# A change to a kernel

A Trainium2 kernel in raw Bass. Each change is traced through the code before it is run; then its result is given, and at the end why.

## The inputs

From the reference program:

~~~python
kernel_name = 'mk_flamingo_gated_d4_seqx_r4_63bc36'
~~~

The reference program's inputs, by name, type and shape:

~~~text
x: float32 [4, 1024, 256]
ctx_1024: float32 [4, 77, 256]
mask_BxSxS2_ik1: int32 [4, 1024, 77]
g_xattn: float32 [4]
g_ffn: float32 [4]
L0_xattn_Wq: float32 [256, 256]
L0_xattn_bq: float32 [256]
L0_xattn_Wk: float32 [256, 256]
L0_xattn_bk: float32 [256]
L0_xattn_Wv: float32 [256, 256]
L0_xattn_bv: float32 [256]
L0_xattn_Wo: float32 [256, 256]
L0_xattn_bo: float32 [256]
L0_ffn_prototypes: float32 [32, 256]
L0_ffn_B: float32 [32, 16, 256]
L0_ffn_A: float32 [32, 256, 16]
L0_ffn_bias: float32 [32, 256]
L0_ffn_temp: float32 []
L1_xattn_w_kv: float32 [256, 2048]
L1_xattn_w_q: float32 [256, 1024]
L1_xattn_w_out1: float32 [1024, 256]
L1_xattn_w_out2: float32 [256, 256]
L1_xattn_gamma: float32 [256]
L1_ffn_w_gate: float32 [1024, 256]
L1_ffn_w_up: float32 [1024, 256]
L1_ffn_w_down: float32 [256, 1024]
L2_xattn_Wk1: float32 [16, 256, 16]
L2_xattn_Wv1: float32 [16, 256, 16]
L2_xattn_Wq1: float32 [16, 256, 16]
L2_xattn_Wo1: float32 [256, 256]
L2_xattn_bo1: float32 [256]
L2_xattn_Wk2: float32 [16, 256, 16]
L2_xattn_Wv2: float32 [16, 256, 16]
L2_xattn_Wq2: float32 [16, 256, 16]
L2_xattn_Wo2: float32 [256, 256]
L2_xattn_bo2: float32 [256]
L2_xattn_Wf: float32 [256, 256]
L2_xattn_bf: float32 [256]
L2_xattn_g1: float32 [256]
L2_xattn_b1: float32 [256]
L2_xattn_g2: float32 [256]
L2_xattn_b2: float32 [256]
L2_xattn_g3: float32 [256]
L2_xattn_b3: float32 [256]
L2_ffn_router_indices: int32 [512, 2]
L2_ffn_routing_weights: float32 [512, 8]
L2_ffn_gate_up_proj: float32 [8, 256, 512]
L2_ffn_gate_up_proj_bias: float32 [8, 512]
L2_ffn_down_proj: float32 [8, 256, 256]
L2_ffn_down_proj_bias: float32 [8, 256]
L3_xattn_Wq: float32 [256, 256]
L3_xattn_bq: float32 [256]
L3_xattn_Wk: float32 [256, 256]
L3_xattn_bk: float32 [256]
L3_xattn_Wv: float32 [256, 256]
L3_xattn_bv: float32 [256]
L3_ffn_gate_kernel: float32 [256, 8]
L3_ffn_w0_kernel: float32 [8, 256, 512]
L3_ffn_w1_kernel: float32 [8, 256, 512]
L3_ffn_wo_kernel: float32 [8, 512, 256]
~~~

## The kernel

This version passes the check below. Parts that the changes do not touch are left out, as marked.

~~~python
from contextlib import ExitStack
import concourse.bass as bass
from concourse import mybir
import numpy as np
P = 128
D = 256
KD = D // P
B, S = 4, 1024
T = B * S // P
TB = S // P
CH = 4
CT = CH * P
NC = 77
H = 16
HH = 8
HK = HH * NC
BK = HK // 2
KCH = -(-HK // P)
KLAST = HK - (KCH - 1) * P
UN = 2 * CH
PBUF = 4
# ... lines 22 to 28 left out
VEC = ["L0_xattn_bo", "L1_xattn_gamma", "L2_xattn_bo1", "L2_xattn_bo2", "L2_xattn_bf",
       "L2_xattn_g1", "L2_xattn_b1", "L2_xattn_g2", "L2_xattn_b2", "L2_xattn_g3", "L2_xattn_b3", "L3_xattn_bv"]
WEIGHTS = {"L0": ["L0_Wq", "L0_Wk", "L0_Wv", "L0_Wo"],
# ... lines 32 to 39 left out
COL = ["L0_xattn_bq", "L0_xattn_bk", "L0_xattn_bv", "L3_xattn_bq", "L3_xattn_bk"]
class Count:
    def __init__(self, sem, start=0):
        self.sem, self.base, self.k = sem, start, 0
# ... lines 44 to 48 left out
class Chip:
    def __init__(self, nc, ctx):
        self.nc, self.ctx = nc, ctx
    def keep(self, name, shape, dt=F32):
        return self.ctx.enter_context(self.nc.sbuf_tensor(name, shape, dt))
# ... lines 54 to 62 left out
    def load(self, sp, names, dram):
        for name in names:
            sp.dma_start(self.w[name], dram[name]).then_inc(self.w_in[name], 16)
    def settle(self, eng):
        eng.sem_inc(self.settled[str(eng.engine)], 1)
    def col(self, name):
        n = COL.index(name)
        return self.cols[:, 2 * n:2 * n + 2]
    def vec(self, name):
        n = VEC.index(name)
# ... lines 73 to 79 stand in the diff
    with ExitStack() as ctx:
        raw_gates = ctx.enter_context(nc.sbuf_tensor("raw_gates", [P, 2 * B], F32))
        gates_in = ctx.enter_context(nc.semaphore("gates_in"))
        zeroed = ctx.enter_context(nc.semaphore("zeroed"))
# ... lines 84 to 104 stand in the diff
            nc.gpsimd.memset(chip.neghalf[:], -0.5)
            nc.gpsimd.memset(chip.half[:], 0.5)
            nc.gpsimd.memset(chip.ones[:], 1.0)
            pool.wait_ge(zeroed, 1)
            nc.gpsimd.affine_select(out=chip.ident[:], in_=chip.ident[:], compare_op=ALU.not_equal, fill=1.0,
# ... lines 110 to 138 left out
def context_stage(chip, dram, kind):
# ... lines 140 to 146 left out
    with ExitStack() as ctx:
        def sb(name, shape, dt=F32):
            return ctx.enter_context(nc.sbuf_tensor(f"{kind}_{name}", shape, dt))
        def sem(name):
            return ctx.enter_context(nc.semaphore(f"{kind}_{name}"))
        S_ps = [ctx.enter_context(nc.psum_tensor(f"{kind}_scores{i}", [P, 2, 512], F32)) for i in range(2)]
        T_ps = ctx.enter_context(nc.psum_tensor(f"{kind}_turned", [P, 1024], F32))
        R_ps = [ctx.enter_context(nc.psum_tensor(f"{kind}_ring{i}", [P, 512], F32)) for i in range(2)]
        ctx_rep = sb("ctx_rep", [P, KD, HK])
        xn = sb("xn", [P, CH, D])
        xT = sb("xT", [P, 2 if fold else 1, KD, CT])
        prob = sb("prob", [P, PBUF, HK])
        probT = sb("probT", [P, 2, 2, KCH, CT])
# ... lines 160 to 193 left out
        rep_done, rep_free = sem("rep_done"), sem("rep_free")
        blocks_done = sem("blocks_done")
        pairs_done = sem("pairs_done")
        stats_done, rstd_done, xn_done, xn_free = sem("stats_done"), sem("rstd_done"), sem("xn_done"), sem("xn_free")
        ring_full, ring_free = sem("ring_full"), sem("ring_free")
        s_full = sem("s_full")
        shifted, exp_done, inv_done, p_done = sem("shifted"), sem("exp_done"), sem("inv_done"), sem("p_done")
        t_full, t_free = sem("t_full"), sem("t_free")
# ... lines 202 to 210 left out
        def rows(c):
            return P if c < KCH - 1 else KLAST
        at = {}
# ... lines 214 to 230 left out
        def _(pe):
            ring = Count(ring_full)
            stepfree = Count(ring_free)
            def bank():
                pe.wait_ge(ring_free, stepfree.up())
                return R_ps[(stepfree.k - 1) % 2]
# ... lines 237 to 385 left out
        def _(act):
# ... lines 387 to 389 left out
            def filled():
                act.wait_ge(ring_full, full.up())
                return R_ps[(full.k - 1) % 2]
# ... lines 393 to 474 left out
        def _(dve):
# ... lines 476 to 484 left out
            first = step.k
            PER = {"L0": 51, "L1": 36, "L2": 32}[kind]
# ... lines 487 to 596 left out
        def _(pool):
# ... lines 598 to 608 left out
            first = step.k
            PER = {"L0": 6, "L1": 6, "L2": 0}[kind]
            BEFORE = 0 if kind == "L2" else 1
            def batch(b, more):
# ... lines 613 to 633 left out
                def out(j, piece):
# ... lines 635 to 642 left out
                    if kind == "L0":
                        pool.wait_ge(ring_free, AHEAD + b * RINGS + 2 + at["res", j, more])
# ... lines 645 to 664 left out
        if kind == "L2":
            @block.sync
            def _(sp):
                sp.sem_inc(x_done, 1)
                def load(g):
                    sp.wait_ge(xn_free, g + 1)
                    chip.settle(sp)
                    sp.dma_start(xn[:], dram["a"][:, bass.ds(g * CH, CH), :]).then_inc(xn_done, 16)
                def batch(b, more):
# ... lines 674 to 676 left out
                    for j in range(2):
                        sp.wait_ge(ring_free, AHEAD + b * RINGS + 2 + at["res", j, more])
# ... lines 679 to 687 left out
def attend_stage(chip, dram, kind):
# ... lines 689 to 692 left out
    masked = normed = kind == "L0"
    G, UNITS = T // CH, 2 * T
    BIG = -1e30
    with ExitStack() as ctx:
        def sb(name, shape, dt=F32):
            return ctx.enter_context(nc.sbuf_tensor(f"{kind}_{name}", shape, dt))
        def sem(name):
            return ctx.enter_context(nc.semaphore(f"{kind}_{name}"))
        S_ps = [ctx.enter_context(nc.psum_tensor(f"{kind}_scores{i}", [P, 2, 512], F32)) for i in range(2)]
        T_ps = ctx.enter_context(nc.psum_tensor(f"{kind}_turned", [P, 1024], F32))
        R_ps = [ctx.enter_context(nc.psum_tensor(f"{kind}_ring{i}", [P, 512], F32)) for i in range(2)]
# ... lines 704 to 712 stand in the diff
            stat, mv, rs, ve = sb("stat", [P, 2, CH, 6]), sb("mv", [P, 2, CH, 2]), sb("rs", [P, 2, CH]), sb("ve", [P, 2, CH])
            nm, nb = sb("nm", [P, 2, CH]), sb("nb", [P, 2, CH])
            gvec = sb("gvec", [P, D])
# ... lines 716 to 722 stand in the diff
        s_full, shifted, exp_done, inv_done, p_done = sem("s_full"), sem("shifted"), sem("exp_done"), sem("inv_done"), sem("p_done")
        t_full, t_free = sem("t_full"), sem("t_free")
# ... lines 725 to 739 stand in the diff
                if b:
                    sp.wait_ge(masks_done, b)
# ... lines 742 to 764 stand in the diff
                sp.wait_ge(stored, 16 * G)
        @block.tensor
        def _(pe):
            if masked:
                pe.wait_ge(chip.loaded, N_LOADED)
            for name in WEIGHTS[kind]:
                pe.wait_ge(chip.w_in[name], 16)
            def bank(fill):
                pe.wait_ge(ring_free, fill + 1)
# ... lines 774 to 814 stand in the diff
                            pe.wait_ge(masks_done, b + 1)
                pe.wait_ge(shifted, U + 1)
                if masked:
                    for a in range(2):
                        nc.tensor.matmul(S_ps[U % 2][:, a, 0:BK], identb[:], wide(maskb[:, b % 2, g % 2 * CH + i, :].unsqueeze(1), [P, 4, NC]),
                                         start=True, stop=False)
                for a in range(2):
                    mm = nc.tensor.matmul(S_ps[U % 2][:, a, 0:BK], qT[64 * a:64 * a + 64, g % 2, hf, i * P:(i + 1) * P],
                                          kblk[64 * a:64 * a + 64, b % 2, hf, :, :].rearrange("p h k -> p (h k)"), start=not masked, stop=True)
                mm.then_inc(s_full, 1)
# ... lines 825 to 858 stand in the diff
            for s in range(UNITS + UN):
# ... lines 860 to 862 left out
                if g + 1 < G:
# ... lines 864 to 867 left out
                if g >= 1:
# ... lines 869 to 872 left out
                    if u == 6:
                        combine(g - 1, 1)
# ... lines 875 to 901 stand in the diff
                    nc.scalar.activation(qT[:, g % 2, m, :], o[:], ACT.Copy).then_inc(ring_free, 1)
            def exp(U):
                act.wait_ge(shifted, U + 3)
                nc.scalar.activation(prob[:, U % PBUF, :], prob[:, U % PBUF, :], ACT.Exp, scale=scale).then_inc(exp_done, 1)
            def turn(U):
                g, u = divmod(U, UN)
                i, hf = u // 2, u % 2
                act.wait_ge(t_full, U + 1)
# ... lines 910 to 922 stand in the diff
                    nc.scalar.activation(res[:, i, :], o[:, 0:D], ACT.Identity, scale=gate).then_inc(ring_free, 1)
                else:
                    if g and i == 0:
                        act.wait_ge(stored, 16 * g)
                    nc.scalar.activation(res[:, i, :], o[:, 0:D], ACT.Copy).then_inc(ring_free, 1)
            def normalise(g, i):
                j = g % 2
# ... lines 930 to 939 stand in the diff
            for i in range(CH if normed else 0):
# ... lines 941 to 943 left out
            for s in range(UNITS + UN):
# ... lines 945 to 952 left out
                if g >= 1:
# ... lines 954 to 957 left out
                    if u == 6:
                        combine(g - 1, 1)
# ... lines 960 to 965 stand in the diff
                    turn(s - LAG)
        @block.vector
        def _(dve):
# ... lines 969 to 972 left out
            def stats(g, half):
# ... lines 974 to 976 left out
                if half:
                    link(ins)
                    chip.settle(dve)
# ... lines 980 to 996 stand in the diff
                ins.then_inc(blocks_done, 1)
# ... lines 998 to 1000 left out
            def unit(U):
                dve.wait_ge(s_full, U + 1)
                s = S_ps[U % 2][:, :, 0:BK].rearrange("p a (h k) -> p a h k", k=NC)
                m = mx[:, U % 2, :].rearrange("p (a h) -> p a h", a=2)
                link(nc.vector.tensor_reduce(m, s, AX.X, ALU.max))
                if U >= PBUF:
                    dve.wait_ge(t_full, U - PBUF + 1)
                nc.vector.tensor_tensor(prob[:, U % PBUF, :].rearrange("p (a h k) -> p a h k", a=2, k=NC), s,
                                        wide(m.unsqueeze(3), [P, 2, 4, NC]), ALU.subtract).then_inc(shifted, 1)
            def total(U):
                dve.wait_ge(exp_done, U + 1)
                link(nc.vector.tensor_reduce(sm[:, U % 4, :], prob[:, U % PBUF, :].rearrange("p (h k) -> p h k", k=NC), AX.X, ALU.add))
                nc.vector.reciprocal(rc[:, U % 4, :], sm[:, U % 4, :]).then_inc(inv_done, 1)
            if masked:
                dve.wait_ge(chip.loaded, N_LOADED)
            for g in range(2 if normed else 0):
# ... lines 1017 to 1025 stand in the diff
                g, u = divmod(s, UN)
                if s < UNITS:
# ... lines 1028 to 1030 left out
                if normed and g + 2 < G:
                    if g == 0 and u == 0:
                        dve.wait_ge(chip.followed, N_FOLLOWED)
                    if u < 2:
                        stats(g + 2, u)
                if g + 2 < G and u == 4:
                    if g % 2:
                        blocks((g + 1) // 2)
                    elif masked:
                        masks(g // 2 + 1)
        @block.gpsimd
        def _(pool):
# ... lines 1043 to 1046 left out
            def rstd(g):
                j = g % 2
                pool.wait_ge(stats_done, g + 1)
                chip.settle(pool)
                link(nc.gpsimd.tensor_scalar(ve[:, j, :], mv[:, j, :, 1], 1e-5, None, ALU.add))
# ... lines 1052 to 1057 stand in the diff
                                        prob[:, U % PBUF, :].rearrange("p (h k) -> p h k", k=NC),
# ... lines 1059 to 1075 stand in the diff
            replicate()
            if normed:
# ... lines 1078 to 1089 stand in the diff
                    if g >= 2 and u < 3:
                        update(g - 2, u + 1)
def pipelined(eng, phases, n=T, unroll=2, ring=2, order=None):
    order = order or range(len(phases))
    depth = len(phases) - 1
    lead = depth + ring + (-depth - ring) % unroll
    def step(s, static):
        for k in order:
# ... lines 1098 to 1113 left out
class Links:
    def __init__(self, eng, sem, per, n=T, start=0, order=None):
        self.eng, self.sem, self.per, self.n, self.start = eng, sem, per, n, start
        self.order = list(order or range(len(per)))
# ... lines 1118 to 1122 left out
    def __call__(self, ins):
        self.k += 1
        ins.then_inc(self.sem, 1)
        self.eng.wait_ge(self.sem, self.value + self.k)
# ... lines 1127 to 1130 left out
def experts_stage(chip, dram):
    nc, w = chip.nc, chip.w
    NE, R = 32, 512
    RK = R // P
    gate = chip.gates[:, B:B + 1]
    with ExitStack() as ctx:
        def sb(name, shape, dt=F32):
            return ctx.enter_context(nc.sbuf_tensor(f"L0F_{name}", shape, dt))
        def sem(name):
            return ctx.enter_context(nc.semaphore(f"L0F_{name}"))
# ... lines 1141 to 1146 left out
        xn, xT = sb("xn", [P, 2, D]), sb("xT", [P, 2, KD, P])
# ... lines 1148 to 1153 left out
        G, Gb = sb("G", [P, 2, NE]), sb("Gb", [P, 2, NE])
# ... lines 1155 to 1157 left out
        s = {n: sem(n) for n in names}
        block = ctx.enter_context(nc.Block())
# ... lines 1160 to 1165 stand in the diff
                pe.wait_ge(chip.w_in[name], 16)
            pe.wait_ge(s["pre"], 1)
# ... lines 1168 to 1186 left out
            def turn_h(t, p):
# ... lines 1188 to 1193 left out
                nc.tensor.transpose(gT_ps[:, 0:P], G[:, p, :], chip.ident[:]).then_inc(s["gT_full"], 1)
# ... lines 1195 to 1204 left out
        def _(act):
            for n in ("xT_free", "d_free", "hT_free", "gT_free", "o_free"):
                act.sem_inc(s[n], 1)
            def copy_x(t, p):
# ... lines 1209 to 1212 left out
                nc.scalar.activation(xT[:, p, :, :].rearrange("p k t -> p (k t)"), xT_ps[:, 0:D], ACT.Copy).then_inc(s["xT_free"], 1)
            def distance(t, p):
                act.wait_ge(s["d_full"], t + 1)
                act.wait_ge(s["G_done"], t + 1)
                nc.scalar.activation(dist[:, p, :], d_ps[:, 0:NE], ACT.Copy, scale=2.0).then_inc(s["d_free"], 1)
# ... lines 1218 to 1220 left out
            def copy_h(t, p):
                act.wait_ge(s["hT_full"], t + 1)
                nc.scalar.activation(hT[:, p, :, :].rearrange("p k t -> p (k t)"), hT_ps[:], ACT.Copy).then_inc(s["hT_free"], 1)
                act.wait_ge(s["gT_full"], t + 1)
                nc.scalar.activation(gT[:, p, :], gT_ps[:, 0:P], ACT.Copy).then_inc(s["gT_free"], 1)
# ... lines 1226 to 1319 left out
def ternary_stage(chip, dram):
# ... lines 1321 to 1325 left out
    with ExitStack() as ctx:
        def sb(name, shape, dt=F32):
            return ctx.enter_context(nc.sbuf_tensor(f"L1F_{name}", shape, dt))
        def sem(name):
            return ctx.enter_context(nc.semaphore(f"L1F_{name}"))
# ... lines 1331 to 1340 left out
        xn, xq, xqb, xT = sb("xn", [P, 2, D]), sb("xq", [P, 2, D]), sb("xqb", [P, 2, D], BF16), sb("xT", [P, 2, KD, P], BF16)
# ... lines 1342 to 1350 left out
        order = ("gate", "up", "down")
# ... lines 1352 to 1535 left out
def routed_stage(chip, dram):
    nc = chip.nc
    E, F, SEQ = 8, 256, 512
    NT = SEQ // P
    N = NT * E
    gate = chip.gates[:, B + 2:B + 3]
    with ExitStack() as ctx:
        def sb(name, shape, dt=F32):
            return ctx.enter_context(nc.sbuf_tensor(f"L2F_{name}", shape, dt))
# ... lines 1545 to 1553 left out
        xn, xT = sb("xn", [P, NT, D]), sb("xT", [P, NT, KD, P])
# ... lines 1555 to 1562 left out
        def _(sp):
# ... lines 1564 to 1566 left out
            for e in range(E):
                cols = slice(e * 2 * F, (e + 1) * 2 * F)
# ... lines 1569 to 1694 left out
def single_stage(chip, dram):
    nc, w = chip.nc, chip.w
    NCP = 80
    gate = chip.gates[:, 3:4]
    with ExitStack() as ctx:
        def sb(name, shape, dt=F32):
            return ctx.enter_context(nc.sbuf_tensor(f"L3_{name}", shape, dt))
# ... lines 1702 to 1707 left out
        xn, xT = sb("xn", [P, 2, D]), sb("xT", [P, 2, KD, P])
# ... lines 1709 to 1714 left out
        NU = 8
# ... lines 1716 to 1760 left out
            def values(t, q):
                pe.wait_ge(s["pT_free"], t + 2)
                pe.wait_ge(s["o_free"], t + 4)
                nc.tensor.matmul(o_ps[:, 0:D], pT[:, q % 2, :], v[:].rearrange("k b d -> k (b d)")[:, bass.ds((t - q) * (D // NU), D)],
                                 start=True, stop=True).then_inc(s["o_full"], 1)
# ... lines 1766 to 1854 left out
def self_stage(chip, dram):
# ... lines 1856 to 1861 left out
    QUADS = H // 4
    VC = HD + 1
    STEPS = [(0, kt) for kt in range(TB // 2)] + [(1, kt) for kt in range(TB)]
    NS = len(STEPS)
    PEAKS = [(i, hs) for i in range(TB) for hs in (((0, 1), (2, 3)) if i < TB // 2 else ((0,), (1,), (2,), (3,)))]
    NP = len(PEAKS)
    SHARE = ((0, 0, 0, 2, 7, 5, 4, 3, 3, 0, 0, 0), (3, 2, 1, 2, 4, 4, 3, 3, 2, 0, 0, 0))
    TURN_AT = 9
    with ExitStack() as ctx:
        def sb(name, shape, dt=F32):
            return ctx.enter_context(nc.sbuf_tensor(f"L2S_{name}", shape, dt))
# ... lines 1873 to 1880 left out
        xT = sb("xT", [P, KD, S])
# ... lines 1882 to 1967 left out
            def load(b, q, which, cols, sem):
                t = {"q": q6, "k": k6}[which]
                chip.settle(sp)
                src = dram["parts"][bass.ds(b * 2 + (0 if which == "q" else 1), 1)]
                for slot, n, p in ((0, 3, 0), (3, 2, 0 if which == "q" else 1), (5, 1, 0 if which == "q" else 2)):
                    sp.dma_start(t[slot * HD:(slot + n) * HD, q % 2, :, cols],
                                 src[:, q, p:p + n, :, :, cols].rearrange("o p d h s -> (o p d) h s")).then_inc(sem, 16)
# ... lines 1975 to 2124 left out
                def values(q, st):
                    c, kt = STEPS[st]
                    step = (QUADS * b + q) * NS + st
                    last = 3 if c == 0 else TB - 1
                    pe.wait_ge(s["exp_done"], 4 * step + 4 + 2)
                    if kt == 0:
                        pe.wait_ge(s["o_copied"], 2 * (QUADS * b + q) + c + 1)
                    lo = low(st)
                    for j in range(4):
                        h = 4 * q + j
                        mm = nc.tensor.matmul(o_ps[32 * j:32 * j + 32, lo:512], v[:, kt, h * VC:h * VC + 32], pT[:, st % 2, j, lo:512],
                                              start=(kt == 0), stop=(kt == last))
                    mm.then_inc(s["pv_done"], 1)
# ... lines 2138 to 2225 left out
        def _(dve):
# ... lines 2227 to 2235 left out
            PER = 2 + QUADS + 2 * QUADS + 5
# ... lines 2237 to 2321 left out
        def _(pool):
# ... lines 2323 to 2332 left out
            PER = 6
# ... lines 2334 to 2372 left out
def mixture_stage(chip, dram):
    nc = chip.nc
    E, F = 8, 512
    FK = F // P
    BLOCKS = T * P * 2 // P + E - 1
    REGION = T * P + P
    NJ = BLOCKS + 1
    RING = 8
    gate = chip.gates[:, B + 3:B + 4]
    with ExitStack() as outer:
        def keep(name, shape, dt=F32):
            return outer.enter_context(nc.sbuf_tensor(f"L3F_{name}", shape, dt))
# ... lines 2385 to 2389 left out
        route_tokens(chip, dram, dict(E=E, F=F, NJ=NJ, REGION=REGION, BLOCKS=BLOCKS, RING=RING, w0=w0, w1=w1, wo=wo, where=where,
                                      share=share, table=table, weights_in=weights_in))
        clear_semaphores(nc)
        expert_blocks(chip, dram, dict(E=E, F=F, FK=FK, NJ=NJ, REGION=REGION, BLOCKS=BLOCKS, w0=w0, w1=w1, wo=wo, table=table,
                                       weights_in=weights_in))
        clear_semaphores(nc)
        combine_results(chip, dram, where, share, gate)
def route_tokens(chip, dram, a):
    nc = chip.nc
    E, F, NJ, REGION, RING = a["E"], a["F"], a["NJ"], a["REGION"], a["RING"]
    where, share, table, weights_in = a["where"], a["share"], a["table"], a["weights_in"]
    with ExitStack() as ctx:
        def sb(name, shape, dt=F32):
            return ctx.enter_context(nc.sbuf_tensor(f"L3R_{name}", shape, dt))
# ... lines 2404 to 2408 left out
        wg, before = sb("wg", [P, KD, E]), sb("before", [P, P])
        regions, steps, jota, seen = sb("regions", [P, E]), sb("steps", [P, T]), sb("jota", [1, NJ]), sb("seen", [P, 2, E])
        stat, mv, ve, rs = sb("stat", [P, 2, 6]), sb("mv", [P, 2, 2]), sb("ve", [P, 2]), sb("rs", [P, 2])
        xn, xT = sb("xn", [P, RING, D]), sb("xT", [P, 2, KD, P])
# ... lines 2413 to 2417 left out
        rows, experts, closer, hots = sb("rows", [P, 2 * T]), sb("experts", [P, 2 * T]), sb("closer", [P, E]), sb("hots", [P, 2 * T, E])
# ... lines 2419 to 2426 left out
        def _(sp):
# ... lines 2428 to 2437 left out
            for e in range(E):
                end = sp.value_load(table[0:1, 2 * NJ + e:2 * NJ + e + 1], min_val=e * REGION, max_val=e * REGION + T * P)
# ... lines 2440 to 2597 left out
def expert_blocks(chip, dram, a):
    nc = chip.nc
    E, F, FK, NJ, REGION, BLOCKS = a["E"], a["F"], a["FK"], a["NJ"], a["REGION"], a["BLOCKS"]
    w0, w1, wo, table = a["w0"], a["w1"], a["wo"], a["table"]
    with ExitStack() as ctx:
        def sb(name, shape, dt=F32):
            return ctx.enter_context(nc.sbuf_tensor(f"L3B_{name}", shape, dt))
# ... lines 2605 to 2609 left out
        xb, xT, y = sb("xb", [P, 2, D]), sb("xT", [P, 2, KD, P]), sb("y", [P, 2, D])
# ... lines 2611 to 2618 left out
        def _(sp):
            def load(j, q):
                if not (isinstance(j, int) and j < 2):
                    sp.wait_ge(s["xT_full"], j - 1)
                    chip.settle(sp)
                row = sp.value_load(table[0:1, bass.ds(j + NJ, 1)], min_val=0, max_val=E * REGION + (E - 1) * P)
                sp.dma_start(xb[:, q, :], dram["rows"][bass.ds(row, P), :]).then_inc(s[f"loaded{q}"], 16)
# ... lines 2626 to 2699 left out
def combine_results(chip, dram, where, share, gate):
    nc = chip.nc
    RING = 4
    with ExitStack() as ctx:
        got = ctx.enter_context(nc.sbuf_tensor("L3C_got", [P, RING, 2, D], F32))
        at = ctx.enter_context(nc.sbuf_tensor("L3C_at", [P, RING, 2], U32))
# ... lines 2706 to 2731 left out
def post_stage(chip, dram):
    nc, w = chip.nc, chip.w
    RING = 4
    gate = chip.gates[:, 2:3]
    with ExitStack() as ctx:
        def sb(name, shape, dt=F32):
            return ctx.enter_context(nc.sbuf_tensor(f"L2P_{name}", shape, dt))
# ... lines 2739 to 2752 left out
        def _(sp):
            def load(t, q):
                if later(t):
                    sp.wait_ge(s["c_done"], t - RING + 1)
                    chip.settle(sp)
                sp.dma_start(r[:, q, :], dram["b"][:, bass.ds(t, 1), :].rearrange("p t d -> p (t d)")).then_inc(s[f"loaded{q}"], 16)
# ... lines 2759 to 2787 left out
        def _(dve):
# ... lines 2789 to 2791 left out
            def bias(t, q):
                dve.wait_ge(s[f"loaded{q}"], (t - q) * (16 // RING) + 16)
                nc.vector.tensor_tensor(r[:, q, :], r[:, q, :], chip.vec("L2_xattn_bo2"), ALU.add).then_inc(s["biased"], 1)
# ... lines 2795 to 2811 left out
            def add(t, q):
                link.enter(6, t)
                dve.wait_ge(s["f_full"], t + 1)
                nc.vector.tensor_tensor(f[:, q, :], f_ps[q % 2][:, 0:D], chip.vec("L2_xattn_bf"), ALU.add).then_inc(s["f_taken"], 1)
# ... lines 2816 to 2832 left out
        def _(pool):
            nc.gpsimd.tensor_scalar(gain[:], chip.vec("L2_xattn_g3"), 1.0, gate, ALU.mult, ALU.mult).then_inc(s["pool_step"], 1)
            nc.gpsimd.tensor_scalar(shift[:], chip.vec("L2_xattn_b3"), 1.0, gate, ALU.mult, ALU.mult).then_inc(s["pool_step"], 1)
# ... lines 2836 to 2851 left out
def clear_semaphores(nc):
# ... lines 2853 to 2860 stand in the diff
        chip = Chip(nc, ctx)
        chip.x = chip.keep("x_sb", [P, T * D])
        chip.ident = chip.keep("ident", [P, P])
        chip.ones = chip.keep("ones", [P, P])
        chip.neghalf = chip.keep("neghalf", [P, 32])
        chip.half = chip.keep("half", [P, 32])
        chip.iota = chip.keep("iota", [P, 32])
        chip.gates = chip.keep("gates", [P, 2 * B])
# ... lines 2869 to 2875 stand in the diff
        chip.w, chip.w_in = {}, {}
        chip.zone(WEIGHTS["L1"], dram, 0)
        chip.zone(WEIGHTS["L2S"] + WEIGHTS["L2"], dram, 0)
        chip.zone(WEIGHTS["L0"] + WEIGHTS["L0F"], dram, ZONE_B)
        chip.zone(WEIGHTS["L1F"], dram, ZONE_B)
        chip.zone(WEIGHTS["L3"], dram, ZONE_B)
        for name in chip.w:
            chip.w_in[name] = ctx.enter_context(nc.semaphore("in_" + name))
        chip.queued = {n: ctx.enter_context(nc.semaphore(n)) for n in ["mrow_in"] + [f"scattered{q}" for q in range(8)] + [f"gathered{q}" for q in range(4)]}
        chip.settled = {str(e.engine): ctx.enter_context(nc.semaphore(f"settled{i}")) for i, e in enumerate((nc.vector, nc.gpsimd, nc.scalar, nc.sync, nc.tensor))}
        dram = dict(dram)
# ... lines 2887 to 2889 left out
        dram["rows"] = nc.dram_tensor("expert_rows", (8 * (T + 1) * P + 8 * P, D), F32, kind="Internal").ap()
# ... lines 2891 to 2917 left out
def lay_out(a):
    tiles = lambda m: m.reshape(T, P, m.shape[-1]).transpose(1, 0, 2)
    ins = {"x": tiles(a["x"]), "mask": tiles(a["mask_BxSxS2_ik1"]), "g_xattn": a["g_xattn"], "g_ffn": a["g_ffn"],
           "ctxT": rows_first(a["ctx_1024"].reshape(B * NC, D).T)}
    p = np.arange(P)
# ... lines 2923 to 2931 stand in the diff
        ins[n] = a[n].reshape(KD, P).T
    ins["L0_Wq"] = rows_first(a["L0_xattn_Wq"].T)
    ins["L0_Wk"] = rows_first(a["L0_xattn_Wk"].T)
    ins["L0_Wv"] = rows_first(a["L0_xattn_Wv"].T)
    ins["L0_Wo"] = rows_first(a["L0_xattn_Wo"].T)
# ... lines 2937 to 2980 left out
    dram = {k: nc.dram_tensor("in_" + k, v.shape, mybir.dt.from_np(v.dtype), kind="ExternalInput").ap()
            for k, v in arrays.items()}
# ... lines 2983 to 2986 left out
~~~

## The check

Each version is built for the chip and then run in the instruction-level simulator with its race detector on. The run must end, and the outputs must be finite and agree with the reference within bounds. A version can fail by a data race, a semaphore race, a deadlock, NaN or inf, wrong values, a read of memory that it has not written, or a refusal by the build. The simulator fills memory that was never written with NaN and refuses most reads of bytes that still belong to an earlier tile.

## Change 1, to the kernel above

~~~diff
--- before.py
+++ after.py
@@ -73,7 +73,7 @@
         return self.vecs[:, n * D:(n + 1) * D]
 def wide(ap, shape):
     return ap.to_broadcast(shape)
-N_LOADED = 16 * (2 + 1 + len(COL) + 1)
+N_LOADED = 16 * (2 + 2 + len(COL) + 1)
 N_FOLLOWED = 16 * (len(VEC) - 1 + B - 1)
 def load_stage(chip, dram):
     nc = chip.nc
@@ -84,21 +84,18 @@
         block = ctx.enter_context(nc.Block())
         @block.sync
         def _(sp):
+            sp.dma_start(chip.x[:, 0:CH * D].rearrange("p (t d) -> p t d", d=D), dram["x"][:, 0:CH, :]).then_inc(chip.loaded, 16)
+            sp.dma_start(chip.ctxT[:], dram["ctxT"]).then_inc(chip.loaded, 16)
+            chip.load(sp, ["L0_Wk"], dram)
+            sp.dma_start(chip.headmask[:], dram["headmask"]).then_inc(chip.loaded, 16)
+            for n, name in enumerate(COL):
+                sp.dma_start(chip.cols[:, 2 * n:2 * n + 2], dram[name]).then_inc(chip.loaded, 16)
+            chip.load(sp, ["L0_Wv", "L0_Wq"], dram)
+            sp.dma_start(chip.x[:, CH * D:TB * D].rearrange("p (t d) -> p t d", d=D), dram["x"][:, CH:TB, :]).then_inc(chip.loaded, 16)
             sp.dma_start(raw_gates[:, 0:B], dram["g_xattn"].partition_broadcast(P)).then_inc(gates_in, 16)
             sp.dma_start(raw_gates[:, B:], dram["g_ffn"].partition_broadcast(P)).then_inc(gates_in, 16)
-            sp.dma_start(chip.ctxT[:], dram["ctxT"]).then_inc(chip.loaded, 16)
-            sp.dma_start(chip.headmask[:], dram["headmask"]).then_inc(chip.loaded, 16)
             sp.dma_start(chip.vec("L0_xattn_bo"), dram["L0_xattn_bo"].partition_broadcast(P)).then_inc(chip.loaded, 16)
-            for n, name in enumerate(COL):
-                sp.dma_start(chip.cols[:, 2 * n:2 * n + 2], dram[name]).then_inc(chip.loaded, 16)
-            sp.dma_start(chip.x[:, 0:TB * D].rearrange("p (t d) -> p t d", d=D),
-                         dram["x"][:, 0:TB, :]).then_inc(chip.loaded, 16)
-            chip.load(sp, WEIGHTS["L0"], dram)
-            for b in range(1, B):
-                sp.dma_start(chip.x[:, b * TB * D:(b + 1) * TB * D].rearrange("p (t d) -> p t d", d=D),
-                             dram["x"][:, b * TB:(b + 1) * TB, :]).then_inc(chip.followed, 16)
-            for name in VEC[1:]:
-                sp.dma_start(chip.vec(name), dram[name].partition_broadcast(P)).then_inc(chip.followed, 16)
+            chip.load(sp, ["L0_Wo"], dram)
         @block.gpsimd
         def _(pool):
             nc.gpsimd.memset(chip.ident[:], 0.0).then_inc(zeroed, 1)
@@ -704,9 +701,9 @@
         xn, xT = sb("xn", [P, CH, D]), sb("xT", [P, KD, CT])
         qT = sb("qT", [P, 2, KD, CT])
         kT, kblk = sb("kT", [P, 2, B * NC]), sb("kblk", [P, 2, 2, 4, NC])
-        vmain, vleft = sb("vmain", [P, B, D]), sb("vleft", [P, B, D])
+        crep = (chip.arena[:, 0:KD * B * 3 * NC] if masked else sb("crep", [P, KD * B * 3 * NC])[:]).rearrange("p (k b n) -> p k b n", k=KD, b=B)
+        vstrip = sb("vstrip", [P, B, 2, 256])
         prob, probT = sb("prob", [P, PBUF, HK]), sb("probT", [P, 2, 2, KCH, CT])
-        crep = probT[:].rearrange("p g f c t -> p (g f c t)")[:, 0:KD * B * 2 * P].rearrange("p (k b n) -> p k b n", k=KD, b=B)
         oT, res = sb("oT", [P, 2, CT]), sb("res", [P, CH, D])
         mx, sm, rc = sb("mx", [P, 2, HH]), sb("sm", [P, 4, HH]), sb("rc", [P, 4, HH])
         if normed:
@@ -716,7 +713,7 @@
         if masked:
             mask_i, maskb, identb = sb("mask_i", [P, TB, NC], I32), sb("maskb", [P, 2, TB, NC], BF16), sb("identb", [P, P], BF16)
         mask_in, masks_done, identb_done = sem("mask_in"), sem("masks_done"), sem("identb_done")
-        blocks_done, rep_done, v_full = sem("blocks_done"), sem("rep_done"), sem("v_full")
+        blocks_done, rep_done = sem("blocks_done"), sem("rep_done")
         v_done = sem("v_done")
         stats_done, rstd_done, xn_done = sem("stats_done"), sem("rstd_done"), sem("xn_done")
         ring_full, ring_free = sem("ring_full"), sem("ring_free")
@@ -725,15 +722,23 @@
         x_done, stored = sem("x_done"), sem("stored")
         dve_step, pool_step = sem("dve_step"), sem("pool_step")
         block = ctx.enter_context(nc.Block())
-        PAIR = 2 * NC
-        def first(g):
-            return 6 + 4 * min(g, G - 1) + 6 * max(0, g - 1)
-        def front_fill(g, n):
-            return (first(g - 1) if g else 2) + n
-        def out_fill(g, n):
-            return first(g + 1) + (4 if g + 2 < G else 0) + n
-        def emptied(fill):
-            return fill + 3
+        AT, WIDTH, HEAD = (0, 32, 96, 160, 224), (32, 64, 64, 64, 32), (0, 0, 2, 4, 6)
+        ROUNDS = (((0, 0), (1, 1), (2, 2), (3, 3)), ((1, 0), (2, 1), (3, 2), (4, 3)))
+        def rows(c):
+            return P if c < KCH - 1 else KLAST
+        def ring_fills():
+            order = [("k", 0), ("k", 1), ("v", 0)] + [("x", 0, dh) for dh in range(KD)] + [("q", 0, m) for m in range(2)]
+            for g in range(G + 1):
+                if g + 1 < G:
+                    order += [("x", g + 1, dh) for dh in range(KD)] + [("q", g + 1, m) for m in range(2)]
+                if g >= 1:
+                    order += [("o", g - 1, m) for m in range(2)] + [("c", g - 1, i) for i in range(CH)]
+                if g % 2 == 0 and g // 2 + 1 < B:
+                    order += [("v", g // 2 + 1)]
+            return {use: n for n, use in enumerate(order)}
+        FILL = ring_fills()
+        def emptied(*use):
+            return FILL[use] + 3
         @block.sync
         def _(sp):
             def mask(b):
@@ -742,23 +747,29 @@
                 sp.dma_start(mask_i[:], dram["mask"][:, b * TB:(b + 1) * TB, :]).then_inc(mask_in, 16)
             def rows_in(g):
                 if g:
-                    sp.wait_ge(ring_full, front_fill(g - 1, 1) + 1)
+                    sp.wait_ge(ring_full, FILL["x", g - 1, 1] + 1)
                     chip.settle(sp)
                 sp.dma_start(xn[:], dram["a"][:, g * CH:(g + 1) * CH, :]).then_inc(xn_done, 16)
             def rows_out(g):
-                sp.wait_ge(ring_free, emptied(out_fill(g, 5)))
+                sp.wait_ge(ring_free, emptied("c", g, CH - 1))
                 chip.settle(sp)
                 sp.dma_start(dram["b"][:, g * CH:(g + 1) * CH, :], res[:]).then_inc(stored, 16)
             if masked:
                 mask(0)
-                chip.load(sp, WEIGHTS["L0F"] + WEIGHTS["L1"], dram)
+                for b in range(1, B):
+                    sp.dma_start(chip.x[:, b * TB * D:(b + 1) * TB * D].rearrange("p (t d) -> p t d", d=D),
+                                 dram["x"][:, b * TB:(b + 1) * TB, :]).then_inc(chip.followed, 16)
+                chip.load(sp, WEIGHTS["L0F"], dram)
+                for name in VEC[1:]:
+                    sp.dma_start(chip.vec(name), dram[name].partition_broadcast(P)).then_inc(chip.followed, 16)
                 for b in range(1, B):
                     mask(b)
             else:
                 rows_in(0)
+                rows_in(1)
                 for g in range(G):
-                    if g + 1 < G:
-                        rows_in(g + 1)
+                    if g + 2 < G:
+                        rows_in(g + 2)
                     if g >= 1:
                         rows_out(g - 1)
                 rows_out(G - 1)
@@ -774,41 +785,40 @@
                 return R_ps[fill % 2]
             def project():
                 for m in range(2):
-                    o = bank(m)
+                    o = bank(FILL["k", m])
                     for k in range(KD):
                         mm = nc.tensor.matmul(o[:, 0:B * NC], w[f"{kind}_Wk"][:, k, m * P:(m + 1) * P], chip.ctxT[:, k, :],
                                               start=(k == 0), stop=(k == KD - 1))
                     mm.then_inc(ring_full, 1)
-            def values():
-                pe.wait_ge(rep_done, 1)
-                for b in range(B):
-                    o = S_ps[b // 2][:, b % 2, :]
-                    for c in range(2):
-                        for k in range(KD):
-                            mm = nc.tensor.matmul(o[:, c * D:(c + 1) * D], crep[:, k, b, c * P:(c + 1) * P], w[f"{kind}_Wv"][:, k, :],
-                                                  start=(k == 0), stop=(k == KD - 1))
-                    mm.then_inc(v_full, 1)
+            def values(b):
+                o = bank(FILL["v", b])[:].rearrange("p (f n) -> p f n", f=2)
+                pe.wait_ge(rep_done, KD)
+                wv = [w[f"{kind}_Wv"][:, k, :].rearrange("p (f n) -> p f n", f=2) for k in range(KD)]
+                for c in range(KCH):
+                    start = c * P % NC
+                    for k in range(KD):
+                        mm = nc.tensor.matmul(o[:, :, AT[c]:AT[c] + WIDTH[c]], crep[:, k, b, start:start + P],
+                                              wv[k][:, :, HEAD[c] * 16:HEAD[c] * 16 + WIDTH[c]], start=(k == 0), stop=(k == KD - 1))
+                mm.then_inc(ring_full, 1)
             def turn_x(g):
                 pe.wait_ge(xn_done, (4 if normed else 16) * (g + 1))
                 for dh in range(KD):
-                    o = bank(front_fill(g, dh))
+                    o = bank(FILL["x", g, dh])
                     for i in range(CH):
                         mm = nc.tensor.transpose(o[:, i * P:(i + 1) * P], xn[:, i, dh * P:(dh + 1) * P], chip.ident[:])
                     mm.then_inc(ring_full, 1)
             def query(g, m):
                 if m == 0:
-                    pe.wait_ge(ring_free, emptied(front_fill(g, 1)))
-                o = bank(front_fill(g, 2 + m))
+                    pe.wait_ge(ring_free, emptied("x", g, 1))
+                o = bank(FILL["q", g, m])
                 for k in range(KD):
                     mm = nc.tensor.matmul(o[:], w[f"{kind}_Wq"][:, k, m * P:(m + 1) * P], xT[:, k, :], start=(k == 0), stop=(k == KD - 1))
                 mm.then_inc(ring_full, 1)
             def scores(U):
                 g, u = divmod(U, UN)
                 i, hf, b = u // 2, u % 2, g // 2
-                if U == 0:
-                    pe.wait_ge(v_done, B)
                 if u == 0:
-                    pe.wait_ge(ring_free, emptied(front_fill(g, 3)))
+                    pe.wait_ge(ring_free, emptied("q", g, 1))
                     if g % 2 == 0:
                         pe.wait_ge(blocks_done, b + 1)
                         if masked:
@@ -825,34 +835,32 @@
             def turn(U):
                 pe.wait_ge(p_done, U + 1)
                 pe.wait_ge(t_free, U + 1)
-                pairs = prob[:, U % PBUF, :].rearrange("p (j k) -> p j k", k=PAIR)
-                for j in range(4):
-                    nc.tensor.transpose(T_ps[:, j * P:(j + 1) * P], pairs[:, j, 0:P], chip.ident[:])
-                for j in range(4):
-                    mm = nc.tensor.matmul(T_ps[32 * j:32 * j + 32, 4 * P:5 * P], pairs[:, j, PAIR - 32:PAIR], chip.ident[:], start=True, stop=True,
-                                          skip_group_check=True)
+                for c in range(KCH):
+                    mm = nc.tensor.transpose(T_ps[0:rows(c), c * P:(c + 1) * P], prob[:, U % PBUF, c * P:c * P + rows(c)], chip.ident[:])
                 mm.then_inc(t_full, 1)
             def gather(g, m):
                 b = g // 2
-                o = bank(out_fill(g, m))
+                o = bank(FILL["o", g, m])
                 pe.wait_ge(t_free, 1 + UN * g + 7 + m)
-                nc.tensor.matmul(o[:], vleft[:, b, m * P:(m + 1) * P], probT[:, g % 2, m, 4, :], start=True, stop=False,
-                                 skip_group_check=True)
-                for j in range(4):
-                    mm = nc.tensor.matmul(o[32 * j:32 * j + 32, :], vmain[:, b, m * P + 32 * j:m * P + 32 * j + 32], probT[:, g % 2, m, j, :],
-                                          start=False, stop=True, skip_group_check=True)
+                if m == 0 and g % 2 == 0:
+                    pe.wait_ge(v_done, b + 1)
+                for n, strips in enumerate(ROUNDS):
+                    for c, j in strips:
+                        at = AT[c] + 32 * j - 16 * HEAD[c]
+                        mm = nc.tensor.matmul(o[32 * j:32 * j + 32, :], vstrip[0:rows(c), b, m, at:at + 32], probT[0:rows(c), g % 2, m, c, :],
+                                              start=(n == 0), stop=(n == 1), skip_group_check=True)
                 mm.then_inc(ring_full, 1)
             def combine(g, i):
                 if i == 0:
-                    pe.wait_ge(ring_free, emptied(out_fill(g, 1)))
-                o = bank(out_fill(g, 2 + i))
+                    pe.wait_ge(ring_free, emptied("o", g, 1))
+                o = bank(FILL["c", g, i])
                 for k in range(KD):
                     mm = nc.tensor.matmul(o[:, 0:D], oT[:, k, i * P:(i + 1) * P], w[f"{kind}_Wo"][:, k, :], start=(k == 0), stop=(k == KD - 1))
                 mm.then_inc(ring_full, 1)
             if masked:
                 pe.wait_ge(identb_done, 1)
             project()
-            values()
+            values(0)
             turn_x(0)
             query(0, 0)
             query(0, 1)
@@ -875,27 +883,30 @@
                         combine(g - 1, 2)
                     if u == 7:
                         combine(g - 1, 3)
+                if u == 7 and g % 2 == 0 and g // 2 + 1 < B:
+                    values(g // 2 + 1)
                 if 0 <= s - LAG < UNITS:
                     turn(s - LAG)
         @block.scalar
         def _(act):
             act.sem_inc(ring_free, 2)
-            act.sem_inc(t_free, 1)
             def filled(fill):
                 act.wait_ge(ring_full, fill + 1)
                 return R_ps[fill % 2]
             def project():
                 for m in range(2):
-                    o = filled(m)
+                    o = filled(FILL["k", m])
                     if masked:
                         nc.scalar.activation(kT[:, m, :], o[:, 0:B * NC], ACT.Identity, bias=chip.col("L0_xattn_bk")[:, m:m + 1]).then_inc(ring_free, 1)
                     else:
                         nc.scalar.activation(kT[:, m, :], o[:, 0:B * NC], ACT.Copy).then_inc(ring_free, 1)
+            def values(b):
+                nc.scalar.activation(vstrip[:, b].rearrange("p f n -> p (f n)"), filled(FILL["v", b])[:], ACT.Copy).then_inc(ring_free, 1)
             def turn_x(g):
                 for dh in range(KD):
-                    nc.scalar.activation(xT[:, dh, :], filled(front_fill(g, dh))[:], ACT.Copy).then_inc(ring_free, 1)
+                    nc.scalar.activation(xT[:, dh, :], filled(FILL["x", g, dh])[:], ACT.Copy).then_inc(ring_free, 1)
             def query(g, m):
-                o = filled(front_fill(g, 2 + m))
+                o = filled(FILL["q", g, m])
                 if masked:
                     nc.scalar.activation(qT[:, g % 2, m, :], o[:], ACT.Identity, bias=chip.col("L0_xattn_bq")[:, m:m + 1]).then_inc(ring_free, 1)
                 else:
@@ -910,13 +921,13 @@
                 nc.scalar.activation(probT[:, g % 2, hf, :, i * P:(i + 1) * P], T_ps[:, 0:KCH * P].rearrange("p (c t) -> p c t", t=P),
                                      ACT.Copy).then_inc(t_free, 1)
             def gather(g, m):
-                o = filled(out_fill(g, m))
+                o = filled(FILL["o", g, m])
                 if masked:
                     nc.scalar.activation(oT[:, m, :], o[:], ACT.Identity, bias=chip.col("L0_xattn_bv")[:, m:m + 1]).then_inc(ring_free, 1)
                 else:
                     nc.scalar.activation(oT[:, m, :], o[:], ACT.Copy).then_inc(ring_free, 1)
             def combine(g, i):
-                o = filled(out_fill(g, 2 + i))
+                o = filled(FILL["c", g, i])
                 if masked:
                     if g:
                         act.wait_ge(x_done, CH * (g - 1) + i + 1)
@@ -930,10 +941,11 @@
                 if i == 0:
                     act.wait_ge(rstd_done, g + 1)
                     if g:
-                        act.wait_ge(ring_full, front_fill(g - 1, 1) + 1)
+                        act.wait_ge(ring_full, FILL["x", g - 1, 1] + 1)
                 nc.scalar.activation(xn[:, i, :], chip.x[:, (CH * g + i) * D:(CH * g + i + 1) * D], ACT.Identity, bias=nb[:, j, i:i + 1],
                                      scale=rs[:, j, i:i + 1]).then_inc(xn_done, 1)
             project()
+            values(0)
             for i in range(CH if normed else 0):
                 normalise(0, i)
             turn_x(0)
@@ -960,6 +972,8 @@
                         combine(g - 1, 2)
                     if u == 7:
                         combine(g - 1, 3)
+                if u == 7 and g % 2 == 0 and g // 2 + 1 < B:
+                    values(g // 2 + 1)
                 if normed and g + 2 < G and 3 <= u <= 6:
                     normalise(g + 2, u - 3)
                 if 0 <= s - LAG < UNITS:
@@ -980,17 +994,9 @@
                     for i in range(CH):
                         ins = nc.vector.bn_aggr(mv[:, j, i, :], stat[:, j, i, :])
                     ins.then_inc(stats_done, 1)
-            def values(b):
-                dve.wait_ge(v_full, b + 1)
-                o = S_ps[b // 2][:, b % 2, :].rearrange("p (c j a d) -> p c j a d", c=2, a=2, d=16)
-                nc.vector.tensor_tensor(vmain[:, b, :].rearrange("p (j a d) -> p j a d", a=2, d=16), o[:, 0],
-                                        wide(chip.headmask[:, HH + 6:HH + 8].unsqueeze(1).unsqueeze(3), [P, HH, 2, 16]), ALU.mult)
-                o = S_ps[b // 2][:, b % 2, D:2 * D].rearrange("p (f h d) -> p f h d", f=2, d=16)
-                nc.vector.tensor_tensor(vleft[:, b, :].rearrange("p (f h d) -> p f h d", f=2, d=16), o,
-                                        wide(chip.headmask[:, HH + 8:HH + 16].unsqueeze(1).unsqueeze(3), [P, 2, HH, 16]), ALU.mult).then_inc(v_done, 1)
             def blocks(b):
                 if b == 0:
-                    dve.wait_ge(ring_free, emptied(1))
+                    dve.wait_ge(ring_free, emptied("k", 1))
                 for m in range(2):
                     ins = nc.vector.tensor_tensor(kblk[:, b % 2, m], wide(kT[:, m, b * NC:(b + 1) * NC].unsqueeze(1), [P, 4, NC]),
                                                   wide(chip.headmask[:, HH + 2:HH + 6].unsqueeze(2), [P, 4, NC]), ALU.mult)
@@ -1017,9 +1023,8 @@
                 stats(g, 0)
                 stats(g, 1)
             blocks(0)
-            for b in range(B):
-                values(b)
             dve.sem_inc(shifted, 2)
+            nc.vector.memset(T_ps[96:P, (KCH - 1) * P:KCH * P], 0.0).then_inc(t_free, 1)
             if masked:
                 masks(0)
             for s in range(UNITS + 1):
@@ -1052,6 +1057,11 @@
                 link(nc.gpsimd.tensor_scalar(nm[:, j, :], mv[:, j, :, 0], -1.0, None, ALU.mult))
                 link(nc.gpsimd.tensor_tensor(rs[:, j, :], ve[:, j, :], chip.neghalf[:, 0:CH], ALU.pow))
                 nc.gpsimd.tensor_tensor(nb[:, j, :], nm[:, j, :], rs[:, j, :], ALU.mult).then_inc(rstd_done, 1)
+            def values(b):
+                v = vstrip[:, b].rearrange("p f (h d) -> p f h d", d=16)
+                pool.wait_ge(ring_free, emptied("v", b))
+                nc.gpsimd.tensor_tensor(v, v, wide(chip.headmask[:, HH + 6:HH + 22].unsqueeze(1).unsqueeze(3), [P, 2, 16, 16]), ALU.mult
+                                        ).then_inc(v_done, 1)
             def divide(U):
                 pool.wait_ge(inv_done, U + 1)
                 nc.gpsimd.tensor_tensor(prob[:, U % PBUF, :].rearrange("p (h k) -> p h k", k=NC),
@@ -1059,17 +1069,13 @@
                                         wide(rc[:, U % 4, :].unsqueeze(2), [P, HH, NC]), ALU.mult).then_inc(p_done, 1)
             def update(g, i):
                 x = chip.x[:, (CH * g + i) * D:(CH * g + i + 1) * D]
-                pool.wait_ge(ring_free, emptied(out_fill(g, 2 + i)))
+                pool.wait_ge(ring_free, emptied("c", g, i))
                 link(nc.gpsimd.tensor_tensor(res[:, i, :], res[:, i, :], gvec[:], ALU.add))
                 nc.gpsimd.tensor_tensor(x, x, res[:, i, :], ALU.add).then_inc(x_done, 1)
             def replicate():
-                ctxs = chip.ctxT[:].rearrange("p k (b n) -> p k b n", n=NC)
                 for k in range(KD):
-                    nc.gpsimd.tensor_copy(crep[:, k, :, 0:NC], ctxs[:, k])
-                    nc.gpsimd.tensor_copy(crep[:, k, :, NC:P], ctxs[:, k, :, 0:P - NC])
-                    ins = nc.gpsimd.tensor_copy(crep[:, k, :, P:].rearrange("p b (j n) -> p b j n", n=32),
-                                                wide(ctxs[:, k, :, NC - 32:NC].unsqueeze(2), [P, B, 4, 32]))
-                ins.then_inc(rep_done, 1)
+                    nc.gpsimd.tensor_copy(crep[:, k].rearrange("p b (j n) -> p b j n", n=NC),
+                                          wide(chip.ctxT[:, k, :].rearrange("p (b n) -> p b n", n=NC).unsqueeze(2), [P, B, 3, NC])).then_inc(rep_done, 1)
             if masked:
                 nc.gpsimd.tensor_copy(identb[:], chip.ident[:]).then_inc(identb_done, 1)
                 pool.wait_ge(chip.loaded, N_LOADED)
@@ -1078,12 +1084,15 @@
                 link(nc.gpsimd.tensor_scalar(gvec[:], chip.vec("L0_xattn_bo"), 1.0, gate, ALU.mult, ALU.mult))
                 rstd(0)
                 rstd(1)
+            values(0)
             for s in range(UNITS + UN + 4):
                 g, u = divmod(s, UN)
                 if 0 <= s - 2 < UNITS:
                     divide(s - 2)
                 if normed and g + 2 < G and u == 2:
                     rstd(g + 2)
+                if u == 0 and g % 2 and g // 2 + 1 < B:
+                    values(g // 2 + 1)
                 if normed:
                     if 1 <= g <= G and u == 7:
                         update(g - 1, 0)
@@ -1160,6 +1169,7 @@
         @block.sync
         def _(sp):
             sp.dma_start(tinv[:], dram["L0F_temp"].partition_broadcast(P)).then_inc(s["temp_in"], 16)
+            chip.load(sp, WEIGHTS["L1"], dram)
         @block.tensor
         def _(pe):
             for name in WEIGHTS["L0F"]:
@@ -2853,8 +2863,13 @@
     with nc.Block() as block:
         @block.gpsimd
         def _(pool):
-            for number in sorted(set(nc.released_uncleared_semaphores)):
-                pool.sem_clear(range(number, number + 1))
+            numbers = sorted(set(nc.released_uncleared_semaphores))
+            for n in numbers:
+                if n - 1 not in numbers:
+                    end = n
+                    while end in numbers:
+                        end += 1
+                    pool.sem_clear(range(n, end))
 def build(nc, dram):
     ctx = ExitStack()
     with ctx:
@@ -2869,7 +2884,7 @@
         chip.vecs = chip.keep("vecs", [P, len(VEC) * D])
         chip.cols = chip.keep("cols", [P, 2 * len(COL)])
         chip.ctxT = chip.keep("ctxT_sb", [P, KD, B * NC])
-        chip.headmask = chip.keep("headmask_sb", [P, HH + 2 + 4 + 2 + HH])
+        chip.headmask = chip.keep("headmask_sb", [P, HH + 2 + 4 + 16])
         chip.loaded = ctx.enter_context(nc.semaphore("loaded"))
         chip.followed = ctx.enter_context(nc.semaphore("followed"))
         chip.arena = chip.keep("weights", [P, ARENA])
@@ -2923,9 +2938,9 @@
     head = (p[:, None] // 16 == np.arange(HH)[None]).astype(np.float32)
     pair = (p[:, None] // 64 == np.arange(2)[None]).astype(np.float32)
     quad = (p[:, None] // 16 % 4 == np.arange(4)[None]).astype(np.float32)
-    own = (p[:, None] >= NC) == np.arange(2)[None]
-    odd = (np.arange(HH)[None] == p[:, None] // 32 * 2 + 1) & (p[:, None] % 32 >= P - (2 * NC - 32))
-    ins["headmask"] = np.concatenate([head, pair, quad, own, odd], 1).astype(np.float32)
+    slots = np.array([(c, h) for c, hs in enumerate(((0, 1), (0, 1, 2, 3), (2, 3, 4, 5), (4, 5, 6, 7), (6, 7))) for h in hs])
+    own = (slots[None, :, 0] * P + p[:, None]) // NC == slots[None, :, 1]
+    ins["headmask"] = np.concatenate([head, pair, quad, own], 1).astype(np.float32)
     for n in VEC:
         ins[n] = a[n]
     for n in COL:
~~~

### Trace

1. Hunks in order.
 - `N_LOADED` becomes 16*(2+2+5+1).
 - Load stage: DMAs reordered, batch-0 x split in two, later x batches and `VEC[1:]` dropped.
 - Attend buffers: `vmain`/`vleft` become `vstrip`; `crep` leaves `probT` for the arena (L0) or its own tensor; `v_full` is gone.
 - Fill arithmetic becomes the `FILL` table.
 - Sync: `followed` DMAs moved here, L1 weights moved out, `rows_in` runs one group further ahead.
 - PE: new `values(b)`, `turn`, `gather`. ACT: `values`, no initial `t_free`. DVE: `values` removed, T_ps memset added. Pool: `values`, new `replicate`.
 - Experts stage: L1 load. `clear_semaphores`: ranges. Headmask: 30 columns.

2. Load counts. `loaded` is raised by x[0:4], ctxT, headmask, five COL, x[4:8] and bo: 10 DMAs, 160. `N_LOADED` = 160. The waits printed take the full total, so DMAs sharing the semaphore do no harm. `followed` still gets 3 x batches and 11 vectors, 14*16, which is `N_FOLLOWED`; they are now issued after `mask(0)` in the attend block. DVE waits for it at g=0,u=0, before `stats(2, 0)`. All four L0 weights are still loaded under their `w_in` semaphores.

3. Is `crep` in the arena overwritten by weights? It takes floats 0..1847 (2*4*231). L0 and L0F weights sit from `ZONE_B`; L1 shares offset 0, but its load now stands in the experts block, a later block than every read of `crep`. The value of `ZONE_B` is not printed, though zone 0 must hold the L1 weights, laid out as that zone. For L2 a separate `crep` is used. L1's PE still waits `chip.w_in[name], 16`.

4. Space. `vstrip` is 4*2*256*4 = 8192 bytes, equal to `vmain`+`vleft`. L2 gains 7392 bytes, while it lacks mask_i (2464), maskb (2464), identb (256), gvec (1024) and the statistics that L0 keeps. So it exceeds the old L0 by about 1 KiB. `ARENA` is left out, so no total can be formed.

5. Does FILL match issue order on PE and ACT? Start: PE runs project (0,1), values(0) (2), turn_x(0) (3,4), query (5,6). ACT runs project, values(0), normalise, turn_x, then the queries. g=0: x(1) 7,8; q(1) 9,10; v(1) 11, called at u=7. g=1: x(2) 12,13; q(2) 14,15; o(0) 16,17; c(0) 18..21. g=2: x(3), q(3), o(1), c(1), then v(2) after `combine(g - 1, 3)` on both engines. The last v(3) is at g=4; at g=6, 6//2+1 = 4 is not below B. The front and out calls are partly in left-out lines, but the removed formula gave the same front-then-out order. `bank` waits fill+1: fill 11 needs 12, that is 2 plus fills 0..9 emptied, so the same bank's fill 9 has been read. `emptied` is 2+fill+1. Consistent.

6. `values(b)` on PE. Starts c*128%77 are 0, 51, 25, 76, 50; the largest end is 204, below 231. Row r of chunk c therefore holds context (128c+r)%77. Each output is [P,2,32 or 64], inside the 2 KiB bank. Five groups share that bank with `start` each. Does a later `start` destroy an earlier group? The Trainium skill on PSUM states that first_mm clears bits, not data; each group finishes both k before the next starts, so the sums remain. Pool writes `crep` with `then_inc(rep_done, 1)` twice, and PE waits KD=2.

7. Masking. ACT copies 512 columns into `vstrip[:, b]`, raising ring_free; Pool waits `emptied("v", b)` and multiplies in place by headmask columns 14..29. Host: 8+2+4 = 14, then 16 slots. Chunk 4, p=104 gives 616//77 = 8, matching no head, hence zero. Pool touches SBUF only. PE waits `v_done, b + 1` before gathering even g, and odd g follows on PE.

8. Gather strips. Heads 2j,2j+1 span keys 154j..154j+153: chunks (0,1), (1,2), (2,3), (3,4), as ROUNDS lists. `at`: c1,j1 64; c2,j2 128; c3,j3 192; c1,j0 32; c2,j1 96; c3,j2 160; c4,j3 224, all the right slots. Can one strip's `start` clear another's sum? The skill gives the zero region as bank by quadrant, and each strip owns one quadrant, so round 1 adds onto round 0. Chunk 4 uses 104 rows on both operands.

9. `turn` writes only partitions 0..103 of chunk 4, while ACT reads 128 of T_ps[:, 0:640]. Who wrote 104..127? `nc.vector.memset(T_ps[96:P, 512:640], 0.0).then_inc(t_free, 1)`, and PE's first `turn` waits t_free 1. The start partition is 96 and the dtype 4 bytes, legal for PSUM. Later transposes do not alter the unnamed rows' data. ACT's first t_free increment follows turn(0), so DVE's and ACT's increments are ordered. The chunks end at bank boundaries: four in one bank, the fifth in the next.

10. Removed waits. `pe.wait_ge(v_done, B)` at U==0 protected S_ps, which is not shared any more. `blocks_done`, `shifted` and the query wait remain. DVE's `blocks(0)` waits for k(1) to be emptied.

11. Deadlock? Pool at s=8 does divide(6), then waits v(1). ACT reaches v(1) at its s=7; PE fills it at its s=7 before `turn(s - LAG)`, needing only q(1,0) emptied earlier. ACT's possible x_done wait at s=23 is combine(1,3), needing update(0,3), which Pool did at s=18. At the start, Pool replicates before rstd and values(0), so ACT's values(0) and then normalise can proceed. No cycle shows in the printed lines.

12. L2 sync. rows_in(2) waits x(1,1), reached in PE group 0; rows_in(3) waits x(2,1) in group 1, then rows_out(0) gives `stored` 16, which combine(1,0) wants in group 2. The tail: rows_in(7) at g=5, rows_out(6) at g=7, rows_out(7) last. `xn` is overwritten only after its transposes completed.

13. `clear_semaphores` covers each maximal run once: from {3,4,5,9} it clears range(3,6) and range(9,10). That is the same set as before.

14. Forecast: no fault appears. The riskiest new access is ACT's read of T_ps rows 104..127, closed by the memset tied to `t_free`; next is `crep` in the arena, closed by moving the L1 load to a later block. What remains is the unformed SBUF total and the left-out lines. The check is expected to be met.

Verdict before the run: it passes the check (chance of passing: 84 in 100).

### Result

The version passed the check. It also gave the right result on a Trainium2 chip.

## Why change 1 passed

A near version failed with a semaphore race:

~~~text
SemaphoreRace: Activation (I-1396) increments semaphore 160:L0_ring_free from 5 to 6 and is not ordered after PE (I-158)'s wait for it >= 5, which can be met by DVE (I-1911) (incremented it to 5) and also by this update: on hardware the wait may pass after either.
~~~

From that version to this one (the hunks that bear on the fault; 3 others are left out):

~~~diff
--- before.py
+++ after.py
@@ -783,7 +783,4 @@
             def bank(fill):
                 pe.wait_ge(ring_free, fill + 1)
-                for b in range(B):
-                    if fill == FILL["v", b] + 2:
-                        pe.wait_ge(v_done, b + 1)
                 return R_ps[fill % 2]
             def project():
@@ -902,4 +901,6 @@
                     else:
                         nc.scalar.activation(kT[:, m, :], o[:, 0:B * NC], ACT.Copy).then_inc(ring_free, 1)
+            def values(b):
+                nc.scalar.activation(vstrip[:, b].rearrange("p f n -> p (f n)"), filled(FILL["v", b])[:], ACT.Copy).then_inc(ring_free, 1)
             def turn_x(g):
                 for dh in range(KD):
@@ -945,4 +946,5 @@
                                      scale=rs[:, j, i:i + 1]).then_inc(xn_done, 1)
             project()
+            values(0)
             for i in range(CH if normed else 0):
                 normalise(0, i)
@@ -971,4 +973,6 @@
                     if u == 7:
                         combine(g - 1, 3)
+                if u == 7 and g % 2 == 0 and g // 2 + 1 < B:
+                    values(g // 2 + 1)
                 if normed and g + 2 < G and 3 <= u <= 6:
                     normalise(g + 2, u - 3)
@@ -991,13 +995,4 @@
                         ins = nc.vector.bn_aggr(mv[:, j, i, :], stat[:, j, i, :])
                     ins.then_inc(stats_done, 1)
-            def values(b):
-                dve.wait_ge(ring_full, FILL["v", b] + 1)
-                if FILL["v", b]:
-                    dve.wait_ge(ring_free, FILL["v", b] + 2)
-                nc.vector.tensor_tensor(vstrip[:, b].rearrange("p f (h d) -> p f h d", d=16),
-                                        R_ps[FILL["v", b] % 2][:].rearrange("p (f h d) -> p f h d", f=2, d=16),
-                                        wide(chip.headmask[:, HH + 6:HH + 22].unsqueeze(1).unsqueeze(3), [P, 2, 16, 16]), ALU.mult).then_inc(v_done, 1)
-                dve.wait_ge(v_done, b + 1)
-                dve.sem_inc(ring_free, 1)
             def blocks(b):
                 if b == 0:
@@ -1029,5 +1024,4 @@
                 stats(g, 1)
             blocks(0)
-            values(0)
             dve.sem_inc(shifted, 2)
             nc.vector.memset(T_ps[96:P, (KCH - 1) * P:KCH * P], 0.0).then_inc(t_free, 1)
@@ -1045,6 +1039,4 @@
                     if u < 2:
                         stats(g + 2, u)
-                if u == 0 and g % 2 and g // 2 + 1 < B:
-                    values(g // 2 + 1)
                 if g + 2 < G and u == 4:
                     if g % 2:
@@ -1066,4 +1058,9 @@
                 link(nc.gpsimd.tensor_tensor(rs[:, j, :], ve[:, j, :], chip.neghalf[:, 0:CH], ALU.pow))
                 nc.gpsimd.tensor_tensor(nb[:, j, :], nm[:, j, :], rs[:, j, :], ALU.mult).then_inc(rstd_done, 1)
+            def values(b):
+                v = vstrip[:, b].rearrange("p f (h d) -> p f h d", d=16)
+                pool.wait_ge(ring_free, emptied("v", b))
+                nc.gpsimd.tensor_tensor(v, v, wide(chip.headmask[:, HH + 6:HH + 22].unsqueeze(1).unsqueeze(3), [P, 2, 16, 16]), ALU.mult
+                                        ).then_inc(v_done, 1)
             def divide(U):
                 pool.wait_ge(inv_done, U + 1)
~~~

The place most easily broken is the two-bank ring's count `ring_free`, which PE reads as "the previous user of this bank is finished". That reading needs each increment that a wait does not count to be ordered after the wait or after the increments that the wait counts.

In the passing kernel every increment comes from ACT: `act.sem_inc(ring_free, 2)`, then one per emptied fill, the values fill included, through `nc.scalar.activation(vstrip[:, b]..., filled(FILL["v", b])[:], ACT.Copy).then_inc(ring_free, 1)`. Pool masks `vstrip` afterwards in SBUF and raises only `v_done`.

In the near version DVE emptied the values bank and did `dve.sem_inc(ring_free, 1)`. `FILL["v", 0]` is 2, so DVE's increment takes the count from 4 to 5 and ACT's for fill 3 takes it to 6. PE's wait for 5 is likely `bank(4)`. ACT may empty fill 3 (bank 1) before DVE signals fill 2 (bank 0), so either engine's increment can make the 5.

The rule behind the message: an increment that a wait does not count, but that could meet it in place of a counted one, must be ordered after that wait or after the increments that the wait counts. The added `pe.wait_ge(v_done, b + 1)` in `bank` held PE off the data but did not order the increments. By the printed lines the bank was still safe, so harm on a chip looks unlikely (not run).

The trace in hindsight. The forecast was right. Step 5 decided most of it: ACT empties fills in the order PE issues them, and step 7 has ACT raising `ring_free` for the values fill. The trace never said that ACT is the sole incrementer of `ring_free`, which is the point the near version broke; only `t_free` got such an ordering check, in step 9. Step 4's "about 1 KiB" is 800 bytes: 7392 less 2464+2464+256+1024+384. Steps 3, 4 and 5 leaned on left-out `ZONE_B`, `ARENA` and the PE and ACT loop lines; the pass settles those doubts for this version in the simulator, and the chip run gave the right result.

To carry over. When emptying a shared PSUM ring moves to another engine, list every engine that increments the ring's free count and check at each wait that every increment it does not count is ordered after the wait or after the increments it counts; an extra wait guarding the data may leave the semaphore race in place.
